# A change to a kernel

A Trainium2 kernel in raw Bass. Each change is traced through the code before it is run; then its result is given, and at the end why.

## The inputs

From the reference program:

~~~python
kernel_name = 'mk_gnn_ffn_d4_gnn_r16_ae2ca6'
~~~

The reference program's inputs, by name, type and shape:

~~~text
x: float32 [3125, 256]
src: int32 [100000]
dst: int32 [100000]
edge_attr_2: float32 [100000, 2]
edge_attr_3: float32 [100000, 3]
edge_weight: float32 [100000]
L0_gnn_W: float32 [256, 256]
L0_gnn_b: float32 [256]
L0_gnn_W1: float32 [256, 256]
L0_gnn_b1: float32 [256]
L0_gnn_W2: float32 [256, 256]
L0_gnn_b2: float32 [256]
L0_ffn_router_w: float32 [8, 256]
L0_ffn_w1: float32 [8, 256, 256]
L0_ffn_b1: float32 [8, 256]
L0_ffn_w2: float32 [8, 256, 256]
L0_ffn_b2: float32 [8, 256]
L1_gnn_W_forward: float32 [64, 256]
L1_gnn_W_reverse: float32 [64, 256]
L1_gnn_attn_forward: float32 [1, 4, 64]
L1_ffn_Wr: float32 [256, 8]
L1_ffn_br: float32 [8]
L1_ffn_ln_g: float32 [8, 256]
L1_ffn_ln_b: float32 [8, 256]
L1_ffn_W1: float32 [8, 256, 1024]
L1_ffn_b1: float32 [8, 1024]
L1_ffn_W2: float32 [8, 1024, 256]
L1_ffn_b2: float32 [8, 256]
L2_gnn_W: float32 [256, 256]
L2_gnn_a_src: float32 [8, 32]
L2_gnn_a_dst: float32 [8, 32]
L2_gnn_edge_W: float32 [256, 3]
L2_gnn_edge_b: float32 [256]
L2_gnn_bias: float32 [256]
L2_ffn_Wg: float32 [8, 256]
L2_ffn_bg: float32 [8]
L2_ffn_W1: float32 [8, 1024, 256]
L2_ffn_b1: float32 [8, 1024]
L2_ffn_W2: float32 [8, 256, 1024]
L2_ffn_b2: float32 [8, 256]
L3_gnn_W: float32 [3, 256, 256]
L3_gnn_b: float32 [3, 256]
L3_ffn_gate_w: float32 [256, 8]
L3_ffn_gate_b: float32 [8]
L3_ffn_w1: float32 [8, 256, 1024]
L3_ffn_b1: float32 [8, 1024]
L3_ffn_w2: float32 [8, 1024, 256]
L3_ffn_b2: float32 [8, 256]
~~~

## The kernel

This version passes the check below. Parts that the changes do not touch are left out, as marked.

~~~python
import math
from contextlib import ExitStack
import numpy as np
import concourse.bass as bass
from concourse import mybir
F32 = mybir.dt.float32
BF16 = mybir.dt.bfloat16
I32 = mybir.dt.int32
ALU = mybir.AluOpType
ACT = mybir.ActivationFunctionType
AX = mybir.AxisListType
P = 128
# ... lines 13 to 19 left out
U = 16
# ... lines 21 to 31 left out
UN = 5
# ... lines 33 to 41 left out
TOK = 512
# ... lines 43 to 77 left out
def cols(t, start, count):
    return t[:, bass.ds(start, count)]
# ... lines 80 to 122 left out
def rank_edges(nc, S, o, beside=None):
# ... lines 124 to 247 left out
    rank_edges(nc, S, by_dst, beside=by_src)
    degrees(nc, S, beside=by_dst)
# ... lines 250 to 257 left out
def degrees(nc, S, beside):
# ... lines 259 to 262 left out
    with Phase(nc, "degree") as ph:
# ... lines 264 to 266 left out
        with nc.Block() as block:
# ... lines 268 to 274 left out
            def _(dve):
# ... lines 276 to 300 left out
                dve.sem_inc(s_deg, 1)
# ... lines 302 to 311 left out
            def _(pe):
                pe.sem_inc(s_mm, 4)
# ... lines 314 to 343 left out
def pipeline(eng, *stages, as_given=False):
    stages = stages if as_given else sorted(stages, key=lambda s: -s[0])
    for b in range(U):
        for lag, stage in stages:
            if b >= lag:
                stage(0, b - lag)
    with eng.Fori(1, LOOPS) as i:
        for b in range(U):
            for lag, stage in stages:
                stage(i if b >= lag else i - 1, (b - lag) % U)
    for b in range(max(lag for lag, _ in stages)):
        for lag, stage in stages:
            if b < lag:
                stage(LOOPS - 1, U + b - lag)
def buffers(region):
    at = [0]
    def take(count, width, dtype=F32):
        words = count * width * (2 if dtype == BF16 else 4) // 4
        v = region[:, at[0]:at[0] + words]
        at[0] += words
        assert at[0] <= region.shape[-1]
        if dtype != F32:
            v = v.bitcast(dtype)
        return v.rearrange("p (b n) -> p b n", b=count)
    return take
# ... lines 369 to 375 left out
def aggregate(nc, S, label, rec, width, ends, weighted):
# ... lines 377 to 380 left out
    with Phase(nc, label) as ph:
# ... lines 382 to 384 left out
        s_hot, s_mm, s_acc = ph.sem("one_hot"), ph.sem("tiles_multiplied"), ph.sem("tiles_added")
        with nc.Block() as block:
# ... lines 387 to 390 left out
            def _(dve):
                def one_hot(i, b):
# ... lines 393 to 405 left out
                dve.sem_inc(s_acc, 1)
                pipeline(dve, (0, one_hot), (3, add))
            @block.tensor
            def _(pe):
                pe.sem_inc(s_mm, U)
# ... lines 411 to 416 left out
def score_edges(nc, S):
    take = buffers(S.T)
    G, IB = take(U, 8), take(1, U)[:, 0, :].bitcast(I32)
    half = U // 2
    tmp = [take(half, 4) for _ in range(4)]
    C3 = view3(S.C, 8)
    rec = view3(S.rec_d, RW)
    with Phase(nc, "l1score") as ph:
# ... lines 425 to 428 left out
        with nc.Block() as block:
            @block.gpsimd
            def _(pool):
                pool.sem_inc(s_done, U)
# ... lines 433 to 451 left out
    with Phase(nc, "l1softmax") as ph:
        s_dve, s_top, s_all, s_neg, s_exp = (ph.sem(n) for n in ("vector_step", "partition_maxima", "maxima", "negated", "exponentials"))
# ... lines 454 to 464 left out
                dve.tensor_scalar(neg, allmax, -1.0, None, ALU.mult).then_inc(s_neg, 1)
                dve.memset(C3[:, :, 4:5], 1.0)
                dve.memset(C3[:, :, 5:8], 0.0)
            @block.gpsimd
            def _(pool):
                pool.wait_ge(s_top, 1)
                pool.partition_all_reduce(allmax, top, P, S.RMAX).then_inc(s_all, 1)
            @block.scalar
            def _(act):
                act.wait_ge(s_neg, 1)
                for h in range(HEADS1):
                    act.activation(C3[:, :, h:h + 1], C3[:, :, h:h + 1], ACT.Exp, bias=neg[:, h:h + 1]).then_inc(s_exp, 1)
                act.wait_ge(s_exp, HEADS1)
def attend_edges(nc, S):
    clear_accumulator(nc, S)
    take = buffers(S.T)
    G, IB = take(U, P), take(1, U)[:, 0, :].bitcast(I32)
    hot, m0, m, R = take(8, P), take(8, F1), take(4, F1), take(8, AW)
    rec, C3 = S.rec_d, view3(S.C, 8)
    with Phase(nc, "l1attend") as ph:
        s_rows, gathered = S.rows_gathered, S.gathered
        S.gathered += LOOPS * 16
        s_index = ph.sem("indices_copied")
        s_fwd, s_msg, s_ready, s_mm, s_acc = (ph.sem(n) for n in (
            "forward_scaled", "message", "rows_weighted", "tiles_multiplied", "tiles_added"))
        with nc.Block() as block:
            @block.gpsimd
            def _(pool):
                gather(pool, S, rec, RW, S.rows128, G, IB, s_rows, s_msg, s_index)
            @block.scalar
            def _(act):
                with act.Fori(0, LOOPS) as i:
                    for b in range(U):
                        t = i * U + b
                        act.wait_ge(s_rows[b], gathered + i * 16 + 16)
                        act.wait_ge(s_mm, t + U - 7)
                        act.copy(R[:, b % 8, D:AW], cols(S.C, t * 8, 8))
                        act.activation(m0[:, b % 8, :], G[:, b, 0:F1], ACT.Copy,
                                       scale=word(rec, RW, t, 2)).then_inc(s_fwd, 1)
            @block.vector
            def _(dve):
                def one_hot(i, b):
                    dve.tensor_scalar(hot[:, b % 8, :], S.iota, word(rec, RW, i * U + b, 1), None, ALU.is_equal)
                def message(i, b):
                    t = i * U + b
                    dve.wait_ge(s_fwd, t + 1)
                    dve.scalar_tensor_tensor(m[:, b % 4, :], G[:, b, F1:2 * F1], word(rec, RW, t, 3), m0[:, b % 8, :],
                                             ALU.mult, ALU.add).then_inc(s_msg, 1)
                def weigh(i, b):
                    t = i * U + b
                    dve.wait_ge(s_msg, t + U + 1)
                    p = C3[:, bass.ds(t, 1), 0:4].rearrange("p a h -> p (a h)").unsqueeze(2)
                    dve.tensor_tensor(R[:, b % 8, 0:D].rearrange("p (h f) -> p h f", h=HEADS1),
                                      spread(m[:, b % 4, :].unsqueeze(1), [P, HEADS1, F1]),
                                      spread(p, [P, HEADS1, F1]), ALU.mult).then_inc(s_ready, 1)
                def add(i, b):
                    if b % 2 == 0:
                        return
                    t = i * U + b
                    dve.wait_ge(s_mm, t + U + 1)
                    n = node_tile(nc, dve, S.ends_d, t)
                    a = S.A[:, bass.ds(n * AW, AW)]
                    dve.wait_ge(s_acc, i * (U // 2) + b // 2 + 1)
                    dve.tensor_tensor(a, a, S.ps[:, b // 2 % 4, 0:AW], ALU.add).then_inc(s_acc, 1)
                dve.sem_inc(s_acc, 1)
                dve.sem_inc(s_msg, U)
                pipeline(dve, (0, one_hot), (1, message), (2, weigh), (5, add))
            @block.tensor
            def _(pe):
                pe.sem_inc(s_mm, U)
                with pe.Fori(0, LOOPS) as i:
                    for b in range(U):
                        t = i * U + b
                        pe.wait_ge(s_ready, t + 1)
                        pe.matmul(S.ps[:, b // 2 % 4, 0:AW], hot[:, b % 8, :], R[:, b % 8, :],
                                  start=(b % 2 == 0), stop=(b % 2 == 1)).then_inc(s_mm, 1)
def edge_logits(nc, S):
    take = buffers(S.T)
    G, IB = take(U, 8), take(1, U)[:, 0, :].bitcast(I32)
    hot, hotT, enc, prod = take(4, P, BF16), take(2, P), take(2, D), take(2, D)
# ... lines 545 to 551 stand in the diff
    sel = take(8, P, BF16)[0:8]
    idb = take(1, P, BF16)[:, 0, :]
    EW = take(1, GROUP * D, BF16)[0:parts, 0, :]
    left = S.A[0:parts, 0:GROUP * D]
    some = S.A[0:parts, GROUP * D:2 * GROUP * D].bitcast(BF16)[:, 0:GROUP * D]
    pick = S.A[0:parts, 2 * GROUP * D:2 * GROUP * D + 3]
    a_parts = S.A[:, 0:NT // GROUP * 3 * words // 2].bitcast(BF16).rearrange("p (g n) -> p g n", n=3 * words)
    a_left = S.C[:, 0:NT * 4]
    hotp = lambda j: S.ps[:, j, 0:P // 2].bitcast(BF16)
    attp = lambda j: S.ps[0:parts, j, P:P + P // 2].bitcast(BF16)
    negb = take(1, 2)[:, 0, 0:1]
    rec, C, M, ps = S.rec_d, S.C, S.M, S.ps
    with Phase(nc, "l2logits") as ph:
        s_rows, gathered = S.rows_gathered, S.gathered
        S.gathered += LOOPS * 16
        s_index = ph.sem("indices_copied")
        s_c, s_w, s_split, s_used, s_pm = (ph.sem(n) for n in (
            "constants", "edge_weights", "weights_split", "maxima", "pair_maxima"))
        s_away = ph.sem("row_distance")
        s_hot, s_att, s_tr, s_hotT = (ph.sem(n) for n in ("one_hot", "attributes", "transposed", "one_hot_T"))
        s_dst, s_enc, s_relu = (ph.sem(n) for n in ("dst_rows", "encoded", "encoded_relu"))
        s_prod, s_dots, s_sum, s_al = (ph.sem(n) for n in ("product", "dots", "dots_and_src", "logits"))
        s_alT, s_alTs, s_spread, s_tm, s_store = (ph.sem(n) for n in (
            "logits_T", "logits_T_copied", "logits_spread", "tile_maxima", "logits_stored"))
        with nc.Block() as block:
            @block.sync
            def _(sp):
                for q in range(6):
                    sp.dma_start(left[q * words:(q + 1) * words, :], S.in_edge_w).then_inc(s_w, 16)
                sp.dma_start(pick, S.in_pick).then_inc(s_w, 16)
                sp.wait_ge(s_w, 112)
            @block.gpsimd
            def _(pool):
                pool.sem_inc(s_sum, U)
                gather(pool, S, rec, RW, S.rows8, G, IB, s_rows, s_sum, s_index)
            @block.vector
            def _(dve):
                dve.sem_inc(s_used, 1)
                dve.memset(M, -BIG).then_inc(s_c, 1)
                dve.memset(negb, -BIG).then_inc(s_c, 1)
                dve.tensor_copy(idb, S.ident).then_inc(s_c, 1)
                dve.tensor_copy(sel, spread(S.ident[0:8, 0:8].unsqueeze(2), [8, 8, P])).then_inc(s_c, 1)
                dve.wait_ge(s_c, 4)
                dve.wait_ge(s_w, 112)
                st = Steps(dve, s_split)
                st.then(dve.memset(EW, 0.0))
                for n in range(3):
                    st.then(dve.tensor_copy(some, left))
                    st.then(dve.tensor_tensor(left, left, some, ALU.subtract))
                    st.then(dve.scalar_tensor_tensor(EW, some, pick[:, n:n + 1], EW, ALU.mult, ALU.add))
                of = view3(rec, RW)[:, :, 4:8].rearrange("p (g b) w -> p g b w", b=GROUP)
                a4 = view3(a_left, 4).rearrange("p (g b) w -> p g b w", b=GROUP)
                for n in range(3):
                    part = a_parts[:, :, n * words:(n + 1) * words].rearrange("p g (b w) -> p g b w", w=4)
                    st.then(dve.tensor_copy(part, of if n == 0 else a4))
                    if n < 2:
                        st.then(dve.tensor_tensor(a4, of if n == 0 else a4, part, ALU.subtract))
                def product(i, b):
                    t, j = i * U + b, b % 2
                    dve.wait_ge(s_dst, t + 1)
                    dve.wait_ge(s_relu, t + 3)
                    dve.tensor_tensor(prod[:, j, :], ps[:, 2 + j, 0:D], enc[:, j, :], ALU.mult).then_inc(s_prod, 1)
                def ends_sum(i, b):
                    dve.wait_ge(s_rows[b], gathered + i * 16 + 16)
                    dve.tensor_tensor(both[:, b % 2, :], G[:, b, :], ps[:, 2 + b % 2, D:AW], ALU.add).then_inc(s_sum, 1)
                def reduce_product(i, b):
                    dve.wait_ge(s_prod, i * U + b + 1)
                    dve.tensor_reduce(dots[:, b % 2, :], prod[:, b % 2, :].rearrange("p (h f) -> p h f", h=HEADS2),
                                      AX.X, ALU.add).then_inc(s_dots, 1)
                def logits(i, b):
                    t, j = i * U + b, b % 2
# ... lines 623 to 629 stand in the diff
                    dve.tensor_reduce(tm[:, j, :], ps[:, 4 + 2 * j:6 + 2 * j, :].rearrange("p k (h n) -> p (k h) n", h=4),
                                      AX.X, ALU.max).then_inc(s_tm, 1)
                def pair_maxima(i, b):
                    if b % 2 == 1:
                        dve.wait_ge(s_tm, i * U + b + 3)
                        dve.tensor_tensor(pm, tm[:, 0, :], tm[:, 1, :], ALU.max).then_inc(s_pm, 1)
                def maxima(i, b):
                    if b % 2 == 1:
                        pair = i * (U // 2) + b // 2
                        n = node_tile(nc, dve, S.ends_d, i * U + b)
                        v = cols(M, n * 8, 8)
                        dve.wait_ge(s_pm, pair + 1)
# ... lines 642 to 648 stand in the diff
                pe.wait_ge(s_c, 4)
                pe.wait_ge(s_split, 15)
                def transposes(i, b):
                    t, j = i * U + b, b % 2
                    pe.wait_ge(s_hot, t + 1)
                    pe.wait_ge(s_relu, t + 1)
                    last = pe.transpose(hotp(j), hot[:, b % 4, :], idb)
                    if b % GROUP == 0:
                        pe.wait_ge(s_att, i * (U // GROUP) + b // GROUP + 1)
                        last = pe.transpose(attp(j), att[:, b // GROUP % 2, :], idb)
                    last.then_inc(s_tr, 1)
                pair_node = [None]
                def rows(i, b):
                    t, j = i * U + b, b % 2
                    pe.wait_ge(s_hotT, t + 1)
                    pe.matmul(ps[:, j, 2 * P:2 * P + D], attT[0:parts, b // GROUP % 2, :],
                              EW[:, b % GROUP * D:(b % GROUP + 1) * D],
                              start=True, stop=True).then_inc(s_enc, 1)
# ... lines 667 to 679 stand in the diff
                    for k in range(2):
                        pe.matmul(ps[:, 4 + 2 * j + k, :], idb, spread(pen[:, b % 8, :].unsqueeze(1), [P, 4, P]),
                                  start=True, stop=False)
                    for h in range(HEADS2):
# ... lines 684 to 693 stand in the diff
                def attributes(i, b):
                    if b % GROUP == 0:
                        g = b // GROUP % 2
                        of = a_parts[:, bass.ds(i * (U // GROUP) + b // GROUP, 1), :].rearrange("p a n -> p (a n)")
                        at = 0
                        for n in (3, 2, 1):
                            last = act.copy(att[:, g, at:at + n * words], of[:, 0:n * words])
                            at += n * words
                        last.then_inc(s_att, 1)
                def copies(i, b):
                    t, j = i * U + b, b % 2
                    act.wait_ge(s_tr, t + 1)
                    if b % GROUP == 0:
                        act.copy(attT[0:parts, b // GROUP % 2, :], attp(j))
                    act.activation(pen[:, b % 8, :], hotp(j), ACT.Identity, bias=negb, scale=BIG)
                    act.copy(hotT[:, j, :], hotp(j)).then_inc(s_hotT, 1)
                def relu(i, b):
                    t, j = i * U + b, b % 2
                    act.wait_ge(s_enc, t + 1)
                    act.activation(enc[:, j, :], ps[:, j, 2 * P:2 * P + D], ACT.Relu).then_inc(s_relu, 1)
                def store(i, b):
# ... lines 715 to 721 stand in the diff
                def one_hot(i, b):
# ... lines 723 to 729 stand in the diff
        with nc.Block() as block:
            @block.vector
            def _(dve):
                st = Steps(dve, s_dve)
                tmp = S.T[:, 0:NT * 4]
                for part in (C[:, 0:NT * 4], C[:, NT * 4:NT * 8], M):
                    v = tmp[:, 0:part.shape[-1]]
                    st.then(dve.tensor_scalar(v, part, 0.2, None, ALU.mult))
                    st.then(dve.tensor_tensor(part, part, v, ALU.max))
                for n in range(3):
                    part = S.Mb[:, n * NB * HEADS2:(n + 1) * NB * HEADS2]
                    st.then(dve.tensor_copy(part, M))
                    st.then(dve.tensor_tensor(M, M, part, ALU.subtract))
def attend_nodes(nc, S):
    clear_accumulator(nc, S)
    take = buffers(S.T)
    G, IB = take(U, D), take(1, U)[:, 0, :].bitcast(I32)
    take = buffers(S.H)
    hot, hotb, hotT, z, R = take(U, P), take(4, P, BF16), take(4, P, BF16), take(2, 8), take(8, AW)
    idb = take(1, P, BF16)[:, 0, :]
    hotp = lambda j: S.ps[:, j, 0:P // 2].bitcast(BF16)
    rec, C, ps = S.rec_d, S.C, S.ps
    with Phase(nc, "l2attend") as ph:
        s_rows, gathered = S.rows_gathered, S.gathered
        S.gathered += LOOPS * 16
        s_index, s_c, s_half = ph.sem("indices_copied"), ph.sem("constants"), ph.sem("one_hot_bf16")
        s_hot, s_tr, s_hotT, s_m, s_z, s_ex, s_R, s_mm, s_acc = (ph.sem(n) for n in (
            "one_hot", "transposed", "one_hot_T", "maxima", "shifted", "exponentials", "rows_weighted",
            "tiles_multiplied", "tiles_added"))
        with nc.Block() as block:
            @block.gpsimd
            def _(pool):
                gather(pool, S, rec, RW, S.rows256, G, IB, s_rows, s_R, s_index)
            @block.vector
            def _(dve):
                dve.tensor_copy(idb, S.ident).then_inc(s_c, 1)
                def one_hot(i, b):
                    dve.tensor_scalar(hot[:, b, :], S.iota, word(rec, RW, i * U + b, 1), None,
                                      ALU.is_equal).then_inc(s_hot, 1)
                def shift(i, b):
                    t, j = i * U + b, b % 2
                    dve.wait_ge(s_m, t + 1)
                    dve.tensor_tensor(z[:, j, :], cols(C, t * 8, 8), ps[:, 2 + j, 0:8],
                                      ALU.subtract).then_inc(s_z, 1)
                def weigh(i, b):
                    t, j = i * U + b, b % 2
                    dve.wait_ge(s_ex, t + 1)
                    dve.wait_ge(s_rows[b], gathered + i * 16 + 16)
                    dve.tensor_tensor(R[:, b % 8, 0:D].rearrange("p (h f) -> p h f", h=HEADS2),
                                      G[:, b, :].rearrange("p (h f) -> p h f", h=HEADS2),
                                      spread(R[:, b % 8, D:AW].unsqueeze(2), [P, HEADS2, F2]),
                                      ALU.mult).then_inc(s_R, 1)
                def add(i, b):
                    if b % 2 == 0:
                        return
                    t = i * U + b
                    dve.wait_ge(s_mm, t + 1)
                    n = node_tile(nc, dve, S.ends_d, t)
                    a = S.A[:, bass.ds(n * AW, AW)]
                    dve.wait_ge(s_acc, i * (U // 2) + b // 2 + 1)
                    dve.tensor_tensor(a, a, ps[:, 4 + b // 2 % 4, 0:AW], ALU.add).then_inc(s_acc, 1)
                dve.sem_inc(s_acc, 1)
                dve.sem_inc(s_R, U)
                dve.sem_inc(s_z, 2)
                pipeline(dve, (0, one_hot), (5, shift), (6, weigh), (9, add))
            @block.tensor
            def _(pe):
                pe.wait_ge(s_c, 1)
                def transposes(i, b):
                    t, j = i * U + b, b % 2
                    pe.wait_ge(s_half, t + 1)
                    pe.transpose(hotp(j), hotb[:, b % 4, :], idb).then_inc(s_tr, 1)
                pair_node = [None]
                def maxima(i, b):
                    t, j = i * U + b, b % 2
                    pe.wait_ge(s_hotT, t + 1)
                    pe.wait_ge(s_z, t + 1)
                    if b % 2 == 0:
                        pair_node[0] = node_tile(nc, pe, S.ends_d, t)
                    n = pair_node[0]
# ... lines 810 to 818 left out
                pipeline(pe, (2, transposes), (4, maxima), (7, products))
            @block.scalar
            def _(act):
                def in_bf16(i, b):
                    act.wait_ge(s_hot, i * U + b + 1)
                    act.copy(hotb[:, b % 4, :], hot[:, b, :]).then_inc(s_half, 1)
                def copies(i, b):
                    t, j = i * U + b, b % 2
                    act.wait_ge(s_tr, t + 1)
                    act.copy(hotT[:, b % 4, :], hotp(j)).then_inc(s_hotT, 1)
# ... lines 829 to 832 left out
                pipeline(act, (1, in_bf16), (2, copies), (5, exps))
def layer_stats(nc, S, label, again=False):
# ... lines 835 to 868 left out
def project(nc, S, label, scratch, prepare, prepare_steps, width, weights, finish, finish_steps,
            stores=(), keep=None, loads=(), out_width=AW):
    take = buffers(scratch)
    rows, rowsT, out = take(UN, D), take(UN, D), take(UN, out_width)
    ps = S.ps
    tr = lambda j: ps[:, j % 3, 0:D]
    pr = lambda j: ps[:, 3 + j, 0:width]
    with Phase(nc, label) as ph:
        s_load = ph.sem("weights_loaded")
        s_rows, s_tr, s_rowsT, s_prod, s_out, s_fin, s_prep = (ph.sem(n) for n in (
            "rows_ready", "transposed", "transposed_copied", "multiplied", "finished", "finish_step", "prepare_step"))
        s_kept = ph.sem("kept")
        s_store = [ph.sem(f"stored_{j}") for j in range(UN)]
        with nc.Block() as block:
            @block.sync
            def _(sp):
# ... lines 885 to 888 left out
                if stores:
                    for j in range(UN):
                        sp.sem_inc(s_store[j], 1)
                    with sp.Fori(0, NB // UN) as i:
                        for j in range(UN):
                            t = i * UN + j
                            sp.wait_ge(s_out, t + UN + 1)
                            for c0, c1, dram in stores:
                                sp.dma_start(dram[bass.ds(t * P, P), :], out[:, j, c0:c1]).then_inc(s_store[j], 16)
                    for j in range(UN):
                        sp.wait_ge(s_store[j], 1 + 16 * len(stores) * (NB // UN))
            @block.vector
            def _(dve):
# ... lines 902 to 904 left out
                dve.sem_inc(s_out, UN)
                with dve.Fori(0, NB // UN) as i:
                    prep.at(i * (prepare_steps * UN))
                    fin.at(i * (finish_steps * UN))
                    for j in range(UN):
                        dve.wait_ge(s_tr, i * UN + j + 1)
                        prepare(dve, i * UN + j, rows[:, j, :], prep).then_inc(s_rows, 1)
                    assert prep.n == prepare_steps * UN, (label, prep.n)
                    for j in range(UN):
                        dve.wait_ge(s_prod, i * UN + j + UN + 1)
                        if stores:
                            dve.wait_ge(s_store[j], i * (16 * len(stores)) + 1)
# ... lines 917 to 919 left out
            def _(pe):
                if loads:
                    pe.wait_ge(s_load, 16 * len(loads))
                pe.sem_inc(s_tr, UN)
                pe.sem_inc(s_prod, UN)
                with pe.Fori(0, NB // UN) as i:
                    for j in range(UN):
                        pe.wait_ge(s_rows, i * UN + j + 1)
                        pe.wait_ge(s_rowsT, i * UN + j + UN - 1)
                        for k in range(KD):
                            last = pe.transpose(tr(j)[:, k * P:(k + 1) * P], rows[:, j, k * P:(k + 1) * P], S.ident)
                        last.then_inc(s_tr, 1)
                    for j in range(UN):
# ... lines 933 to 937 left out
                        last.then_inc(s_prod, 1)
            @block.scalar
            def _(act):
                act.sem_inc(s_rowsT, UN)
                with act.Fori(0, NB // UN) as i:
                    for j in range(UN):
                        act.wait_ge(s_tr, i * UN + j + UN + 1)
                        act.wait_ge(s_prod, i * UN + j + 1)
                        if keep is not None:
                            act.wait_ge(s_kept, i * UN + j + 1)
                        act.copy(rowsT[:, j, :], tr(j)).then_inc(s_rowsT, 1)
            @block.gpsimd
            def _(pool):
                if keep is not None:
                    pool.sem_inc(s_kept, UN)
# ... lines 953 to 958 left out
def normalised(S, factor):
    def prepare(dve, t, rows, step):
        return dve.tensor_scalar(rows, cols(S.X, t * D, D), cols(S.mean, t, 1), cols(factor, t, 1),
                                 ALU.subtract, ALU.mult)
    return prepare
def moe_prepare(nc, S, layer, residual=False):
# ... lines 965 to 969 left out
    def prepare(dve, t, rows, step):
        if again:
            step.then(plain(dve, t, rows, step))
            return dve.tensor_scalar(rows, rows, cols(S.rstd2, t, 1), None, ALU.mult)
        if residual:
            step.then(plain(dve, t, rows, step))
            return dve.tensor_tensor(cols(S.X, t * D, D), cols(S.X, t * D, D), rows, ALU.add)
        return plain(dve, t, rows, step)
    def finish(dve, t, product, out, step):
        if again:
            return dve.scalar_tensor_tensor(cols(S.logits, t * EXPERTS, EXPERTS), product, cols(S.inv2, t, 1), bias,
                                            ALU.mult, ALU.add)
        if bias is not None:
            return dve.tensor_tensor(cols(S.logits, t * EXPERTS, EXPERTS), product, bias, ALU.add)
        return dve.tensor_copy(cols(S.logits, t * EXPERTS, EXPERTS), product)
    project(nc, S, f"{layer}router", S.A, prepare, int(again or residual), EXPERTS, wr, finish, 0,
            keep=S.T, out_width=8)
def route(nc, S, layer):
    n = NB * EXPERTS
    take = buffers(S.H)
    flat = lambda: take(1, n)[:, 0, :]
    small = lambda: take(1, NB)[:, 0, :]
# ... lines 992 to 994 left out
    count, upto, owner = take(1, EXPERTS)[:, 0, :], take(1, EXPERTS)[:, 0, :], take(1, 32)[:, 0, 0:tiles]
    counti = take(1, EXPERTS)[:, 0, :].bitcast(I32)
    e3 = lambda ap: view3(ap, EXPERTS)
    wide = lambda ap: spread(ap.unsqueeze(2), [P, NB, EXPERTS])
    with Phase(nc, f"{layer}route") as ph:
        s_dve, s_exp, s_in, s_chosen, s_count = (ph.sem(x) for x in ("vector_step", "exponentials", "shifted", "chosen", "counts"))
        with nc.Block() as block:
            @block.vector
            def _(dve):
# ... lines 1004 to 1017 left out
                def places():
                    dve.sem_inc(s_chosen, 1)
# ... lines 1020 to 1042 left out
                def rows(c, onehot):
# ... lines 1044 to 1054 left out
                if layer == "L3":
# ... lines 1056 to 1061 left out
                    rows(0, first)
# ... lines 1063 to 1065 left out
                if layer != "L0":
                    op(members, first, second, ALU.add)
                    places()
                    rows(0, first)
                    rows(1, second)
# ... lines 1071 to 1103 left out
def place_tokens(nc, S, layer):
    with Phase(nc, f"{layer}tokens") as ph:
        s_rows, s_step = ph.sem("rows_normalised"), ph.sem("once_normalised")
        with nc.Block() as block:
            @block.vector
            def _(dve):
                with dve.Fori(0, NB) as t:
                    rows = cols(S.T, t * D, D)
                    last = dve.tensor_scalar(rows, cols(S.X, t * D, D), cols(S.mean, t, 1), cols(S.rstd, t, 1),
                                             ALU.subtract, ALU.mult)
                    if layer == "L1":
                        last.then_inc(s_step, 1)
                        dve.wait_ge(s_step, t + 1)
                        last = dve.tensor_scalar(rows, rows, cols(S.rstd2, t, 1), None, ALU.mult)
# ... lines 1118 to 1162 left out
def dispatched_experts(nc, S, layer, hidden, func, w1, w2, b2):
# ... lines 1164 to 1172 left out
    ps = S.ps
    rows = lambda table, g: table[bass.ds(g * TOK, TOK), :].rearrange("(p n) d -> p (n d)", p=P)
    with Phase(nc, f"{layer}tiles") as ph:
        s_w = [ph.sem(f"weights_and_tokens_{q}") for q in range(2)]
        s_store = [ph.sem(f"outputs_stored_{q}") for q in range(2)]
        s_tr, s_xT, s_h, s_hT, s_y, s_yb = (ph.sem(x) for x in (
            "tokens_transposed", "tokens_T", "hidden", "hidden_T", "outputs", "biased"))
        with nc.Block() as block:
            @block.sync
            def _(sp):
                def load(g, q):
                    e = owner(nc, S, sp, g)
                    sp.dma_start(X[q], rows(S.tokens, g)).then_inc(s_w[q], 16)
# ... lines 1186 to 1188 left out
                for q in range(2):
                    sp.sem_inc(s_store[q], 16)
                    load(q, q)
                with sp.Fori(1, tiles // 2) as i:
                    for q in range(2):
                        sp.wait_ge(s_yb, (i * 2 + q) * SUB)
                        sp.dma_start(rows(S.outputs, i * 2 + q - 2), Y[q]).then_inc(s_store[q], 16)
                        load(i * 2 + q, q)
                for q in range(2):
                    sp.wait_ge(s_yb, (tiles + q) * SUB)
                    sp.dma_start(rows(S.outputs, tiles - 2 + q), Y[q]).then_inc(s_store[q], 16)
                for q in range(2):
                    sp.wait_ge(s_store[q], 16 + 16 * (tiles // 2))
            @block.tensor
            def _(pe):
                pe.sem_inc(s_y, 1)
                def transposes(i, q):
                    pe.wait_ge(s_w[q], i * 64 + 64)
                    for k in range(KD):
                        for n in range(SUB):
                            last = pe.transpose(ps[:, 6 + k, n * P:(n + 1) * P], X[q][:, n * D + k * P:n * D + (k + 1) * P], S.ident)
# ... lines 1210 to 1235 left out
            def _(act):
                act.sem_inc(s_hT, 2)
# ... lines 1238 to 1247 left out
            def _(dve):
                dve.sem_inc(s_yb, SUB)
# ... lines 1250 to 1260 left out
                def tile(i, q, final):
# ... lines 1262 to 1265 left out
                    dve.wait_ge(s_store[q], i * 16 + 16)
# ... lines 1267 to 1275 left out
def experts(nc, S, layer, hidden, func, w1, w2, b2, target, beside):
# ... lines 1277 to 1285 left out
    ps = S.ps
    per_expert = CHUNKS * CT
    with Phase(nc, f"{layer}experts") as ph:
# ... lines 1289 to 1291 left out
        with nc.Block() as block:
# ... lines 1293 to 1308 left out
            def _(pe):
                pe.sem_inc(s_h, 1)
                pe.sem_inc(s_y, 1)
# ... lines 1312 to 1336 left out
            def _(act):
                act.sem_inc(s_hT, 2)
# ... lines 1339 to 1350 left out
            def _(dve):
                dve.sem_inc(s_yb, 2)
                dve.sem_inc(s_add, 1)
# ... lines 1354 to 1378 left out
def build(nc, a, out):
# ... lines 1380 to 1382 left out
    S.tokens, S.outputs = dram("tokens", (TOK * max(TILES.values()), D)), dram("outputs", (TOK * max(TILES.values()), D))
    S.sorted_d = dram("edges_by_destination", (P * NT + EC, RW))
    S.sorted_s = dram("edges_by_source", (P * NT + EC, 4))
    S.rows256 = dram("node_rows_256", (NP, D))
    S.rows128 = dram("node_rows_128", (NP, P))
    S.rows8 = dram("node_rows_8", (NP, 8))
    S.in_ends, S.raw_d, S.raw_s, S.in_edge_w, S.in_pick = a["ends"], a["records_d"], a["records_s"], a["edge_w"], a["pick"]
    with ExitStack() as ctx:
        def sb(name, width, dtype=F32, parts=P):
            return ctx.enter_context(nc.sbuf_tensor(name, [parts, width], dtype))[:, :]
        S.X, S.H, S.T = sb("X", NB * D), sb("H", NB * AW), sb("T", KD * NP)
        S.A, S.CW, S.rec_d = sb("A", NB * AW), sb("CW", 8192), sb("rec_d", NT * RW)
        S.rec_s, S.C = S.CW[:, 0:NT * 4], S.CW[:, 0:NT * 8]
        S.ends_d, S.ends_s = sb("ends_d", NT, I32, 1), sb("ends_s", NT, I32, 1)
        S.slots, S.weights, S.owners = sb("slots", 2 * NB, I32), sb("weights", 2 * NB), sb("owners", 32, I32, 1)
        S.stage, S.slots_d = sb("stage", UP * (RW + 1)), sb("slots_d", EC)
        S.scrap, S.Mb = sb("scrap", 1), sb("Mb", 3 * NB * HEADS2, BF16)
        S.PRM, S.M = sb("PRM", PARAMS), sb("M", NB * HEADS2)
        S.iota, S.ident, S.before, S.ones = sb("iota", P), sb("ident", P), sb("before", P), sb("ones", P)
        S.logits, S.comb = sb("logits", NB * EXPERTS), sb("comb", NB * EXPERTS)
        (S.mean, S.rstd, S.rstd2, S.inv2, S.dinv, S.out_deg, S.out_norm, S.in_norm, S.both) = (
            sb(name, NB) for name in ("mean", "rstd", "rstd2", "inv2", "dinv", "out_deg", "out_norm", "in_norm", "both"))
        S.ps = ctx.enter_context(nc.psum_tensor("ps", [P, 8, 512], F32))[:, :, :]
        S.rows_gathered = [ctx.enter_context(nc.semaphore(f"rows_gathered_{b}")) for b in range(U)]
        S.gathered, S.stored_so_far = 0, [0] * UP
        S.records_stored = [ctx.enter_context(nc.semaphore(f"records_stored_{b}")) for b in range(UP)]
        S.tokens_moved = [ctx.enter_context(nc.semaphore(f"tokens_moved_{b}")) for b in range(2 * UN)]
        S.moved = [0] * (2 * UN)
        program(nc, S, a, out)
def start(nc, S, a):
    numbers, own = S.A[:, 0:P].bitcast(I32), S.A[:, P:P + 1].bitcast(I32)
    ownf = S.A[:, P + 1:P + 2]
    with Phase(nc, "start") as ph:
        s_zero, s_zeros = ph.sem("zeros_made"), ph.sem("zeros_stored")
        s_load, s_iota, s_dve = ph.sem("loaded"), ph.sem("numbers"), ph.sem("vector_step")
        with nc.Block() as block:
# ... lines 1419 to 1433 left out
            def _(dve):
# ... lines 1435 to 1440 left out
                st.then(dve.tensor_scalar(S.ident, S.iota, ownf, None, ALU.is_equal))
# ... lines 1442 to 1444 left out
def first_graph(nc, S, a):
    layer_stats(nc, S, "L0gstats")
    W = S.A[:, 4000:4000 + KD * D].rearrange("p (k n) -> p k n", k=KD)
    def scaled(dve, t, product, out, step):
        step.then(dve.tensor_scalar(out[:, 0:D], product, cols(S.dinv, t, 1), None, ALU.mult))
# ... lines 1450 to 1455 left out
    def gathered(dve, t, rows, step):
        step.then(dve.tensor_tensor(rows, cols(S.A, t * AW, D), cols(S.H, t * AW, D), ALU.add))
        return dve.scalar_tensor_tensor(rows, rows, cols(S.dinv, t, 1), b, ALU.mult, ALU.add)
    def relu(dve, t, product, out, step):
        step.then(dve.tensor_tensor(out[:, 0:D], product, b1, ALU.add))
        return dve.tensor_scalar(cols(S.H, t * AW, D), out[:, 0:D], 0.0, None, ALU.max)
    project(nc, S, "L0mlp1", S.T, gathered, 1, D, W, relu, 1,
            loads=[(W, chunked(a["L0_W1"])), (b, a["rows"][:, 0:D]), (b1, a["rows"][:, D:2 * D])])
    def again(dve, t, rows, step):
        return dve.tensor_copy(rows, cols(S.H, t * AW, D))
    project(nc, S, "L0mlp2", S.T, again, 0, D, W, added(S, b), 1,
            loads=[(W, chunked(a["L0_W2"])), (b, a["rows"][:, 2 * D:3 * D])])
def added(S, bias):
    def finish(dve, t, product, out, step):
        step.then(dve.tensor_tensor(out[:, 0:D], product, bias, ALU.add))
# ... lines 1471 to 1497 left out
def second_graph(nc, S, a):
# ... lines 1499 to 1506 left out
    def copied(dve, t, product, out, step):
        return dve.tensor_copy(out[:, 0:width], product)
# ... lines 1509 to 1527 left out
def normalise_heads(nc, S, label, heads, guard, bias=None):
# ... lines 1529 to 1555 left out
def third_graph(nc, S, a):
# ... lines 1557 to 1564 left out
    def copied(dve, t, product, out, step):
        step.then(dve.tensor_copy(out[:, 0:width], product))
# ... lines 1567 to 1571 left out
    normalise_heads(nc, S, "L2out", HEADS2, ALU.max, a["rows"][:, 3 * D:4 * D])
def fourth_graph(nc, S, a):
    layer_stats(nc, S, "L3gstats")
    with Phase(nc, "L3in") as ph:
        s_dve, s_rows, s_store = ph.sem("vector_step"), ph.sem("rows"), ph.sem("stored")
        with nc.Block() as block:
            @block.vector
            def _(dve):
                Steps(dve, s_dve).then(dve.tensor_tensor(S.both, S.rstd, S.out_norm, ALU.mult))
                with dve.Fori(0, NB) as t:
                    dve.tensor_scalar(cols(S.H, t * D, D), cols(S.X, t * D, D), cols(S.mean, t, 1), cols(S.both, t, 1),
                                      ALU.subtract, ALU.mult).then_inc(s_rows, 1)
            @block.sync
            def _(sp):
                sp.wait_ge(s_rows, NB)
                sp.dma_start(S.rows256.rearrange("(t p) n -> p t n", p=P), view3(S.H[:, 0:NB * D], D)).then_inc(s_store, 16)
                sp.wait_ge(s_store, 16)
    W = S.T[:, 4000:4000 + KD * D].rearrange("p (k n) -> p k n", k=KD)
    b = S.T[:, 4600:4600 + D]
    def gathered(dve, t, rows, step):
        return dve.tensor_scalar(rows, cols(S.A, t * AW, D), cols(S.in_norm, t, 1), None, ALU.mult)
    def relu(dve, t, product, out, step):
        step.then(dve.tensor_tensor(out[:, 0:D], product, b, ALU.add))
        return dve.tensor_scalar(out[:, 0:D], out[:, 0:D], 0.0, cols(S.out_norm, t, 1), ALU.max, ALU.mult)
    for hop in range(3):
        aggregate(nc, S, f"L3edges{hop}", S.rec_d, RW, S.ends_d, False)
        last = hop == 2
        project(nc, S, f"L3hop{hop}", S.T, gathered, 0, D, W, added(S, b) if last else relu, 1,
                stores=[] if last else [(0, D, S.rows256)],
                loads=[(W, chunked(a["L3_W"][hop * D:(hop + 1) * D, :])), (b, a["rows"][:, (4 + hop) * D:(5 + hop) * D])])
# ... lines 1602 to 1654 left out
def layout(v):
# ... lines 1656 to 1675 left out
    a["rows"] = rows_on_all(np.concatenate([f32("L0_gnn_b"), f32("L0_gnn_b1"), f32("L0_gnn_b2"), f32("L2_gnn_bias"), f32("L3_gnn_b").reshape(-1)]))
# ... lines 1677 to 1706 left out
~~~

## The check

Each version is built for the chip and then run in the instruction-level simulator with its race detector on. The run must end, and the outputs must be finite and agree with the reference within bounds. A version can fail by a data race, a semaphore race, a deadlock, NaN or inf, wrong values, a read of memory that it has not written, or a refusal by the build. The simulator fills memory that was never written with NaN and refuses most reads of bytes that still belong to an earlier tile.

## Change 1, to the kernel above

~~~diff
--- before.py
+++ after.py
@@ -545,7 +545,7 @@
     words = 4 * GROUP
     parts = 6 * words
     att, attT = take(2, parts, BF16), take(2, P, BF16)
-    dots, both, al, tm = take(2, 8), take(2, 8), take(2, 8), take(2, 8)
+    dots, both, al, tm = take(2, 8), take(2, 8), take(4, 8), take(2, 8)
     pm = take(1, 8)[:, 0, :]
     away = take(2, P, BF16)
     alT, pen = take(2, P, BF16), take(8, P, BF16)
@@ -623,7 +623,7 @@
                     dve.wait_ge(s_dots, t + 1)
                     dve.wait_ge(s_sum, t + U + 1)
                     dve.wait_ge(s_store, t + 1)
-                    dve.tensor_tensor(al[:, j, :], dots[:, j, :], both[:, j, :], ALU.add).then_inc(s_al, 1)
+                    dve.tensor_tensor(al[:, b % 4, :], dots[:, j, :], both[:, j, :], ALU.add).then_inc(s_al, 1)
                 def tile_maxima(i, b):
                     t, j = i * U + b, b % 2
                     dve.wait_ge(s_spread, t + 1)
@@ -642,7 +642,7 @@
                         dve.wait_ge(s_used, pair + 1)
                         dve.tensor_tensor(v, v, pm, ALU.max).then_inc(s_used, 1)
                 dve.sem_inc(s_tm, 2)
-                pipeline(dve, (6, tile_maxima), (3, product), (3, ends_sum), (6, pair_maxima), (3, reduce_product), (6, maxima),
+                pipeline(dve, (7, tile_maxima), (3, product), (3, ends_sum), (7, pair_maxima), (3, reduce_product), (7, maxima),
                          (3, logits), as_given=True)
             @block.tensor
             def _(pe):
@@ -667,13 +667,14 @@
                     if b % 2 == 0:
                         pair_node[0] = node_tile(nc, pe, S.ends_d, t)
                     n = pair_node[0]
+                    pe.wait_ge(s_sum, t + U - 1)
                     pe.matmul(ps[:, 2 + j, 0:AW], hotT[:, j, :], S.H[:, bass.ds(n * AW, AW)],
                               start=True, stop=True).then_inc(s_dst, 1)
                 def turn_logits(i, b):
                     t, j = i * U + b, b % 2
                     pe.wait_ge(s_al, t + 1)
                     pe.wait_ge(s_tm, t + 1)
-                    pe.transpose(ps[0:8, 4 + 2 * j, 0:P], al[:, j, :], S.ident).then_inc(s_alT, 1)
+                    pe.transpose(ps[0:8, 4 + 2 * j, 0:P], al[:, b % 4, :], S.ident).then_inc(s_alT, 1)
                 def spread_logits(i, b):
                     t, j = i * U + b, b % 2
                     pe.wait_ge(s_alTs, t + 1)
@@ -684,10 +685,10 @@
                         last = pe.matmul(ps[:, 4 + 2 * j + h // 4, (h % 4) * P:(h % 4 + 1) * P], sel[:, h, :],
                                          alT[0:8, j, :], start=False, stop=(h % 4 == 3))
                     last.then_inc(s_spread, 1)
-                pipeline(pe, (1, transposes), (2, rows), (4, turn_logits), (5, spread_logits))
+                pipeline(pe, (1, transposes), (2, rows), (5, turn_logits), (6, spread_logits))
             @block.scalar
             def _(act):
-                act.sem_inc(s_store, 2)
+                act.sem_inc(s_store, 4)
                 act.sem_inc(s_relu, 2)
                 act.wait_ge(s_c, 4)
                 act.wait_ge(s_split, 15)
@@ -715,7 +716,7 @@
                     t, j = i * U + b, b % 2
                     act.wait_ge(s_alT, t + 1)
                     act.copy(alT[0:8, j, :], ps[0:8, 4 + 2 * j, 0:P]).then_inc(s_alTs, 1)
-                    act.copy(cols(C, t * 8, 8), al[:, j, :]).then_inc(s_store, 1)
+                    act.copy(cols(C, t * 8, 8), al[:, b % 4, :]).then_inc(s_store, 1)
                 def distance(i, b):
                     act.activation(away[:, b % 2, :], S.iota, ACT.Abs, scale=-1.0,
                                    bias=word(rec, RW, i * U + b, 1)).then_inc(s_away, 1)
@@ -723,7 +724,7 @@
                     act.wait_ge(s_away, i * U + b + 1)
                     act.activation(hot[:, b % 4, :], away[:, b % 2, :], ACT.Relu, scale=-1.0,
                                    bias=S.ones[:, 0:1]).then_inc(s_hot, 1)
-                pipeline(act, (4, store), (2, relu), (0, distance), (1, copies), (0, attributes), (0, one_hot),
+                pipeline(act, (5, store), (2, relu), (0, distance), (1, copies), (0, attributes), (0, one_hot),
                          as_given=True)
     with Phase(nc, "l2leaky") as ph:
         s_dve = ph.sem("vector_step")
~~~

### Trace

1. Hunks in diff order.
 - Allocation: `al` grows from `take(2, 8)` to `take(4, 8)` in `S.T`, which is 64 more bytes per partition.
 - `logits` writes `al[:, b % 4, :]`. `dots` and `both` keep slot `j = b % 2`.
 - DVE: `tile_maxima`, `pair_maxima` and `maxima` move from lag 6 to lag 7.
 - PE `rows`: new `pe.wait_ge(s_sum, t + U - 1)` after the `enc` matmul and before the matmul into PSUM bank `2 + j`.
 - PE `turn_logits`: reads `al[:, b % 4, :]`.
 - PE lags: `turn_logits` 4 to 5, `spread_logits` 5 to 6.
 - ACT: `s_store` is seeded with 4 instead of 2.
 - ACT `store` reads `al[:, b % 4, :]` and moves from lag 4 to lag 5.

2. `al` slots. Logits(t) waits `s_store >= t + 1`. With seed 4 this means t-3 stores are done, so tiles 0..t-4 are stored. Tile 4 waits for 5, which is 4 plus store(0); slot 0 was last used by tile 0. Store(0) itself waited `s_alT >= 1`, so the PE transpose of that slot is finished too. U = 16 is a multiple of 4, so slots stay aligned over trips. In the first loop trip, t = 16 uses slot 0, last held by tile 12. The three uses agree, and the operands keep their dtype and shape.

3. `s_sum` counts. Pool adds U = 16 and each `ends_sum` adds 1. Rows(0) waits for 15 and rows(1) for 16; both are met by the Pool seed. Rows(2) waits for 17, which is `ends_sum`(0). Could `ends_sum`(0) count before the seed? It waits on `s_rows[0]`, filled by the gather that Pool issues after the seed, so no. Rows(t) therefore overwrites bank `2 + j` only after `ends_sum`(t-2). Product(t-2) stands just before it on the Vector engine, which the Trainium skill describes as a strict FIFO, so its read of that bank is finished too.

4. Deadlock? At PE step s the order is spread(s-6), turn(s-5), rows(s-2), transposes(s-1), since the PE list is sorted by falling lag.
 - Spread(s-6) needs store(s-6), ACT step s-1. Turn(s-5) needs logits(s-5), DVE step s-2, and by `s_tm >= t + 1` with seed 2, tile_maxima(s-7), the first stage of DVE step s.
 - That stage needs spread(s-7), PE step s-1.
 - Rows(s-2) needs copies(s-2), ACT step s-1, and ends_sum(s-4), DVE step s-1.
 - ACT step s needs turn(s-5), rows(s-2) and transposes(s-1) of PE step s. Product(s-3) in DVE step s needs rows(s-3) and relu(s-3) of step s-1.
 Every need points to an earlier step or an earlier stage, so no cycle. The longest lag, 7, is below U, so the tail is well formed.

5. Other two-slot buffers on DVE. Reduce_product(t+1) waits for product(t+1), which was issued after logits(t); so logits(t) has finished before ends_sum(t+2) and reduce_product(t+2) reuse `both` and `dots`. Product(t+2) follows logits(t), which waited `s_dots >= t + 1`, so `prod` is free. These close.

6. `alT`, `pen` and banks 4 to 7. Turn(t) waits for tile_maxima(t-2), which waited for spread(t-2); banks and `alT[j]` are free. Copies(t) runs at ACT step t+1, after store(t-4), which waited for turn(t-4); spread(t-5) precedes that on PE, so `pen` slot t-8 is free. For t = 8 this is store(4) and spread(3), past spread(0).

7. `enc`, two slots: what keeps relu(t), which writes `enc[:, j, :]`, behind product(t-2), which reads it? The relu stage has only `act.wait_ge(s_enc, t + 1)`. `s_enc` is raised by the first matmul of rows(t). The new `s_sum` wait stands after that matmul, so it does not hold this increment back.

 Old schedule: at PE step t+2, turn(t-2) came before rows(t) and waited `s_al >= t - 1`. Logits(t-2) follows product(t-2), so `enc` was safe.
 New schedule: at PE step t+2 the turn stage is turn(t-3), which waits for logits(t-3) only. That is one tile short.

8. Middle trip, t = 20. Turn(17) waits `s_tm >= 18`, so 16 tile maxima, through tile 15. Tile_maxima(15) is at DVE step 22, after product(18) at step 21. Relu(20) is therefore behind product(18) by this other route. The steady state closes.

9. First trips, where `s_tm` has its seed.
 - t = 2: PE step 4 has no turn stage, since its lag is 5. Rows(2) waits `s_hotT >= 3`, runs the `enc` matmul and raises `s_enc` to 3.
 - Back along that chain: copies(2) waits `s_tr >= 3`; transposes(2) waits `s_relu >= 3` (seed 2 plus relu(0)) and `s_hot >= 3`; it follows rows(1), whose new wait of 16 is met by the Pool seed. No link contains product(0).
 - ACT step 4 has no store, whose lag is 5. Relu(2) then writes `enc[:, 0, :]`.
 - Product(0) waits `s_dst >= 1` and `s_relu >= 3`, then reads `enc[:, 0, :]`. It raises `s_prod`, which only DVE waits on in the printed stages.
 So Activation's write for tile 2 and Vector's read for tile 0 of the same bytes have no order between them.

10. Is one tile the whole of it? At t = 3, turn(0) waits `s_al >= 1`, and rows(2) waited `s_sum >= 17`; both give tile 0, while relu(3) needs product(1). At t = 4, turn(1) and the `s_sum >= 18` of rows(3) give tile 1, while relu(4) needs product(2). From t = 5, turn(2) waits `s_tm >= 3`, which is tile_maxima(0) at DVE step 7, after product(3). The hole is tiles 2 to 4. For product(1), `ends_sum`(0) before it waits on a gather DMA, but rows(2)'s second matmul also waits there, so that wait holds back relu(3) as well.

11. Remaining places. `hotT`: copies(2) waits for transposes(2), issued after rows(1) and so after rows(0), so its slot is free. Banks 0 and 1: transposes(t) still waits for relu(t-2). `hot`: one_hot(t) follows copies(t-1), which waited for transposes(t-1). None of these leaned on the moved stage.

12. Weighing. The slot counts, the seed, the bank `2 + j` guard and the lags all hold. The delayed `turn_logits` also carried the order for `enc`, and in the pipeline's fill nothing replaces it, because the added wait stands below the matmul that releases `relu`. The missing order exists on every run, though the bytes may well come out right in practice; a detector that goes by semaphore order should report it in phase `l2logits`. The forecast is a data race on `enc` between `relu` and `product`.

Verdict before the run: it fails with a data race (chance of passing: 14 in 100).

### Result

The version failed with a data race.

~~~text
RaceCondition: Single-core race (core 0)
WRITE(T) without proper synchronization with prior op READ(T) which is DVE instruction #8906, but this WRITE is only synchronized with DVE instructions through #8905.
Prior Instruction I-9692 : DVE TensorTensor wait:S[l2logits_encoded_relu]>=3 out=[dt.float32@T_set+1168:[[6400, 128], [1, 256]]] in=[dt.float32@ps_set+1024:[[4096, 128], [1, 256]], dt.float32@T_set+656:[[6400, 128], [1, 256]]] op=AluOpType.mult  update:S[l2logits_product]++1
Current Instruction I-11448 : ACT Activation wait:S[l2logits_encoded]>=3 out=[dt.float32@T_set+656:[[6400, 128], [1, 256]]] in=[dt.float32@ps_set+256:[[4096, 128], [1, 256]], 0, 1, 0] func=ActivationFunctionType.Relu  update:S[l2logits_encoded_relu]++1
~~~

## Trying a fix

Steps 7 and 9 found this. I-11448 is relu(2) writing slot 0 of `enc` (T+656); I-9692 is product(0), DVE #8906, reading it. The added `s_sum` wait stands below the matmul that raises `s_enc`; it must stand above, since `ends_sum`(t-2) follows product(t-2).

~~~diff
--- before.py
+++ after.py
@@ -662,4 +662,5 @@
                     t, j = i * U + b, b % 2
                     pe.wait_ge(s_hotT, t + 1)
+                    pe.wait_ge(s_sum, t + U - 1)
                     pe.matmul(ps[:, j, 2 * P:2 * P + D], attT[0:parts, b // GROUP % 2, :],
                               EW[:, b % GROUP * D:(b % GROUP + 1) * D],
@@ -668,5 +669,4 @@
                         pair_node[0] = node_tile(nc, pe, S.ends_d, t)
                     n = pair_node[0]
-                    pe.wait_ge(s_sum, t + U - 1)
                     pe.matmul(ps[:, 2 + j, 0:AW], hotT[:, j, :], S.H[:, bass.ds(n * AW, AW)],
                               start=True, stop=True).then_inc(s_dst, 1)
~~~

Relu(t) waits for the `enc` matmul of rows(t), which now waits for `ends_sum`(t-2) and so for product(t-2), fill included. Bank `2 + j` keeps its guard, because the second matmul stands later on the same engine. Product(t-2) and `ends_sum`(t-2) need rows(t-2), relu(t-2) and a gather, nothing from rows(t), so no cycle arises. Counts and space stay. The remaining risk is a second race that the first one hid. Chance of passing: 90 in 100.

The patched version passed the check.

The run confirms that the patched version clears the check, simulator only; it was not run on a chip. The patch cures the fault. It orders more than the pair needs: the `enc` matmul and `relu(t)` now also wait for the gather behind `ends_sum(t-2)`, as they did before change 1 through `logits(t-2)`, though `enc` needs only `product(t-2)`. So "it must stand above" is too strong: a wait in `relu` on a seeded `s_prod`, with `reduce_product` raised to match, would order the pair too.

## Why change 1 failed

Before the change, `turn_logits` at lag 4 protected `enc`: at PE step 4 `turn_logits(0)` stood before `rows(2)`, and its `s_al >= 1` put `logits(0)`, and so `product(0)`, ahead of the matmul that releases `relu(2)`.

The rule that a write must be ordered after the earlier read is the message's. The Trainium skill's architecture page calls unsynchronised access by independent engines a real hazard, so a chip could multiply by tile 2's rows; not run.

The trace in hindsight. The forecast of the trace was right. Step 9 decided it, with the very pair in the message, and step 7 had found the cause, the order that `turn_logits` carried. Steps 8 and 10 hold when recounted: `turn(17)` rests on `product(18)`, and `turn(2)` on `tile_maxima(0)`, past `product(3)`. The result settles that the checker objects at tile 2. The further pairs at tiles 3 and 4 are not named by the message; in the patched version the wait above the `enc` matmul covers them too.

To carry over. When a pipeline stage moves to a later lag, list every buffer whose reuse was ordered only through that stage's waits, and check the fill steps separately, where seeded semaphores and absent stages can drop an order the steady state still has.
